# A change to a kernel

A Trainium2 kernel in raw Bass. Each change is traced through the code before it is run; then its result is given, and at the end why.

## The inputs

From the reference program:

~~~python
kernel_name = 'mk_metaformer_d1_conv_nchw128_r4_97de3a'
~~~

The reference program's inputs, by name, type and shape:

~~~text
x: float32 [8, 32, 16, 16]
L0_conv_freq_weights: float32 [32]
L0_conv_wq: float32 [32, 32]
L0_conv_bq: float32 [32]
L0_conv_wk: float32 [32, 32]
L0_conv_bk: float32 [32]
L0_conv_wv: float32 [32, 32]
L0_conv_bv: float32 [32]
L0_conv_wo: float32 [32, 32]
L0_conv_bo: float32 [32]
L0_ffn_gate_w: float32 [16, 32]
L0_ffn_gate_b: float32 [16]
L0_ffn_weight1: float32 [16, 33, 128]
L0_ffn_weight2: float32 [16, 129, 32]
~~~

## The kernel

This version passes the check below. Lines that stand in the diff are not repeated here, as marked.

~~~python
from contextlib import ExitStack
import numpy as np
import concourse.bass as bass
from concourse import mybir
B, C, H, W = 8, 32, 16, 16
N = H * W
GROUPS = 2
B4 = B // GROUPS
P = B4 * C
HALF = N // 2
# ... lines 11 to 27 stand in the diff
        out[name] = slice(at, at + width)
        at += width
# ... lines 30 to 37 stand in the diff
            where, width = columns(cols)
            tile = sb(name, [P, width])
            return tile, {k: tile[:, s] for k, s in where.items()}
        norm_tile, nw = unpack("norm_tile", NORM_COLS)
        proj_tile, pw = unpack("proj_tile", PROJ_COLS)
        gate_tile, gw = unpack("gate_tile", GATE_COLS)
        ffn_tile, fw = unpack("ffn_tile", FFN_COLS)
        ident = pw["ident"]
        x_sb = sb("x_sb", [P, GROUPS, N])
        eps = sb("eps", [P, 2])
        sq = sb("sq", [P, GROUPS, N])
        log_var = sb("log_var", [P, GROUPS, N])
        rstd = sb("rstd", [P, GROUPS, N])
        y = sb("y", [P, GROUPS, N])
# ... lines 52 to 65 stand in the diff
        ones_row = sb("ones_row", [1, N])
        top = sb("top", [P, K])
        neg_top = sb("neg_top", [P, 1])
        marked = sb("marked", [P, N])
        chosen = sb("chosen", [P, N])
        gexp = sb("gexp", [P, N])
        gsum = sb("gsum", [P, 1])
        grcp = sb("grcp", [P, 1])
        gprob = sb("gprob", [P, N])
        gprobT = sb("gprobT", [P, 2, P])
# ... lines 76 to 105 stand in the diff
        xc_done, sq_done, var_done = sem("xc_done"), sem("sq_done"), sem("var_done")
        log_done, rstd_done, y_done = sem("log_done"), sem("rstd_done"), sem("y_done")
        wvo_done, wvo_copied = sem("wvo_done"), sem("wvo_copied")
# ... lines 109 to 116 stand in the diff
        mark_done, chosen_done, gexp_done = sem("mark_done"), sem("chosen_done"), sem("gexp_done")
        grcp_done, gprob_done = sem("grcp_done"), sem("gprob_done")
        tok_done, tok_copied, gpT_done, gpT_copied = sem("tok_done"), sem("tok_copied"), sem("gpT_done"), sem("gpT_copied")
        pool_done, pool_copied, stack_done, stack_copied = sem("pool_done"), sem("pool_copied"), sem("stack_done"), sem("stack_copied")
        hid_done, gelu_done, eo_done, eo_copied = sem("hid_done"), sem("gelu_done"), sem("eo_done"), sem("eo_copied")
        tiled_done, tiled_copied, scat_done = sem("tiled_done"), sem("tiled_copied"), sem("scat_done")
        result_done, stored = sem("result_done"), sem("stored")
        x_cm = x.rearrange("(g b) c h w -> g (b c) (h w)", g=GROUPS)
        out_cm = out.rearrange("(g b) c h w -> g (b c) (h w)", g=GROUPS)
        block = ctx.enter_context(nc.Block())
        @block.sync
# ... lines 128 to 146 stand in the diff
            for g in range(GROUPS):
                act.wait_ge(var_done, g + 1)
                nc.scalar.activation(log_var[:, g, :], var_ps[g], ACT.Ln, bias=eps[:, 0:1]).then_inc(log_done, 1)
                act.wait_ge(log_done, g + 1)
                nc.scalar.activation(rstd[:, g, :], log_var[:, g, :], ACT.Exp, scale=-0.5).then_inc(rstd_done, 1)
# ... lines 152 to 202 stand in the diff
                                               ALU.mult, ALU.mult).then_inc(y_done, 1)
            for g in range(GROUPS):
# ... lines 205 to 251 stand in the diff
                                           ALU.mult, ALU.mult).then_inc(gprob_done, 1)
            dve.wait_ge(gpT_done, 1)
            nc.vector.tensor_copy(gprobT[:, :, :], gpT_ps).then_inc(gpT_copied, 1)
            dve.wait_ge(pool_done, 1)
            nc.vector.tensor_tensor(pooled[:, :], pool_ps, gw["own_batch"], ALU.mult).then_inc(pool_copied, 1)
            dve.wait_ge(stack_done, 1)
            nc.vector.tensor_tensor(pooled_bd[:, :, :, :], stack_ps,
# ... lines 259 to 267 stand in the diff
                dve.wait_ge(scat_done, g + 1)
                nc.vector.tensor_tensor(result[:, g, :], scat_ps[g], t[:, g, :], ALU.add).then_inc(result_done, 1)
# ... lines 270 to 301 stand in the diff
                        if g and h == 0:
                            pe.wait_ge(exp_done, 2 * (b4 + 1))
                        rows = slice(C * b4, C * (b4 + 1))
                        s = mm(score_ps[b4][:, h, :], q[rows, g, h * HALF:(h + 1) * HALF], k[rows, g, :],
                               start=True, stop=True)
# ... lines 307 to 335 stand in the diff
                if b >= 1:
# ... lines 337 to 349 stand in the diff
                last = mm(logit_ps, gw["gate"][:, g * P:(g + 1) * P], tn[:, g, :],
                          start=False, stop=(g == GROUPS - 1))
            last.then_inc(logit_done, 1)
            for g in range(GROUPS):
                for h in range(2):
                    last = nc.tensor.transpose(tok_ps[:, g, h, :], tn[:, g, h * HALF:(h + 1) * HALF], ident)
            last.then_inc(tok_done, 1)
            pe.wait_ge(gprob_done, 1)
            for h in range(2):
                last = nc.tensor.transpose(gpT_ps[:, h, :], gprob[:, h * HALF:(h + 1) * HALF], ident)
            last.then_inc(gpT_done, 1)
            pe.wait_ge(gpT_copied, 1)
            pe.wait_ge(tok_copied, 1)
            for g in range(GROUPS):
                rows = slice(g * B4 * E, (g + 1) * B4 * E)
                for h in range(2):
                    last = mm(pool_ps[:, rows], tn_tok[:, g, h, :], gprobT[:, h, rows],
                              start=(h == 0), stop=(h == 1))
            last.then_inc(pool_done, 1)
            pe.wait_ge(pool_copied, 1)
# ... lines 370 to 375 stand in the diff
                          pooled_bd[:, j, :, :].rearrange("p b e -> p (b e)"),
# ... lines 377 to 389 stand in the diff
                   start=True, stop=True).then_inc(scat_done, 1)
def block_diagonal(w):
    r, c = w.shape
    d = np.zeros((B4, r, B4, c), w.dtype)
    for b4 in range(B4):
        d[b4, :, b4, :] = w
    return d.reshape(B4 * r, B4 * c)
def packed(cols, parts):
    where, width = columns(cols)
    a = np.zeros((P, width), np.float32)
    for name, part in parts.items():
        a[0:part.shape[0], where[name]] = part
    return a
def kernel(x, L0_conv_freq_weights, L0_conv_wq, L0_conv_bq, L0_conv_wk, L0_conv_bk, L0_conv_wv, L0_conv_bv,
           L0_conv_wo, L0_conv_bo, L0_ffn_gate_w, L0_ffn_gate_b, L0_ffn_weight1, L0_ffn_weight2):
    import concourse.bacc as bacc
    from concourse.bass_utils import run_bass_kernel_spmd
    f = lambda a: np.asarray(a)
    eye = np.eye(C, dtype=np.float32)
    average = block_diagonal(np.full((C, C), 1.0 / C, np.float32))
    per_channel = lambda a: np.tile(f(a), B4).reshape(P, 1)
    row = np.arange(P)
    gate = np.zeros((P, GROUPS, GROUPS, B4 * E), np.float32)
    for g in range(GROUPS):
        gate[:, g, g, :] = block_diagonal(f(L0_ffn_gate_w).T)
    slot = np.zeros((E4, C, J, B, E4), np.float32)
    for e4 in range(E4):
        slot[e4, :, :, :, e4] = 1.0
    expert = np.zeros((J, E4, J, B, E4), np.float32)
    for e in range(E):
        expert[e // E4, e % E4, e // E4, :, e % E4] = 1.0
    w1, w2 = f(L0_ffn_weight1), f(L0_ffn_weight2)
    arrays = {
        "x": np.ascontiguousarray(f(x)),
        "norm_pack": packed(NORM_COLS, {
            "center": np.eye(P, dtype=np.float32) - average, "average": average,
            "freq": per_channel(L0_conv_freq_weights), "bq": per_channel(L0_conv_bq),
            "bk": per_channel(L0_conv_bk), "bv": per_channel(L0_conv_bv), "bo": per_channel(L0_conv_bo)}),
        "proj_pack": packed(PROJ_COLS, {
            "wq": block_diagonal(f(L0_conv_wq).T), "wk": block_diagonal(f(L0_conv_wk).T),
            "wv": block_diagonal(f(L0_conv_wv)), "wo": block_diagonal(f(L0_conv_wo).T),
            "ident": np.eye(P, dtype=np.float32)}),
        "gate_pack": packed(GATE_COLS, {
            "gate": gate.reshape(P, GROUPS * P), "gate_b": np.tile(f(L0_ffn_gate_b), B).reshape(1, P),
            "own_batch": (row[:, None] // C == (row[None, :] // E) % B4).astype(np.float32),
            "stack": np.tile(eye, (B4, B4)),
            "own_slot": slot.reshape(P, P),
            "own_rows": (row[:, None] // E == np.arange(GROUPS * P)[None, :] // C).astype(np.float32)}),
        "ffn_pack": packed(FFN_COLS, {
# ... lines 439 to 445 stand in the diff
    out = nc.dram_tensor("out", (B, C, H, W), F32, kind="ExternalOutput").ap()
    build(nc, *args, out)
    r = run_bass_kernel_spmd(nc, [arrays], core_ids=[0])
    return r.results[0]["out"]
~~~

## The check

Each version is built for the chip and then run in the instruction-level simulator with its race detector on. The run must end, and the outputs must be finite and agree with the reference within bounds. A version can fail by a data race, a semaphore race, a deadlock, NaN or inf, wrong values, a read of memory that it has not written, or a refusal by the build. The simulator fills memory that was never written with NaN and refuses most reads of bytes that still belong to an earlier tile.

## Change 1, to the kernel above

~~~diff
--- before.py
+++ after.py
@@ -11,17 +11,22 @@
 E, K, HID = 16, 8, 128
 E4 = P // C
 J = E // E4
+START_WARM = 6
 LN_C_EPS, LN_T_EPS = 1e-6, 1e-5
 SCALE = float(C) ** -0.5
+P_SCALE = 4096.0
+PARTS = 3
 NOT_A_LOGIT = float(np.finfo(np.float32).min)
 F32 = mybir.dt.float32
+BF16 = mybir.dt.bfloat16
+F16 = mybir.dt.float16
 ALU = mybir.AluOpType
 ACT = mybir.ActivationFunctionType
 AX = mybir.AxisListType
 NORM_COLS = {"center": P, "average": P, "freq": 1, "bq": 1, "bk": 1, "bv": 1, "bo": 1}
 PROJ_COLS = {"wq": P, "wk": P, "wv": P, "wo": P, "ident": P}
 GATE_COLS = {"gate": GROUPS * P, "gate_b": P, "own_batch": P, "stack": P, "own_slot": P, "own_rows": GROUPS * P}
-FFN_COLS = {"w1": J * HID, "w2": E * C, "b1": HID, "expert_of": P, "b2": E, "tiled_ident": GROUPS * P}
+FFN_COLS = {"w1": J * HID, "w2": E * C, "b1": HID, "expert_of": P, "row_expert": P, "b2": C, "tiled_ident": GROUPS * P}
 def columns(cols):
     at, out = 0, {}
     for name, width in cols.items():
@@ -30,8 +35,8 @@
     return out, at
 def build(nc, x, norm_pack, proj_pack, gate_pack, ffn_pack, out):
     with ExitStack() as ctx:
-        def sb(name, shape):
-            return ctx.enter_context(nc.sbuf_tensor(name, shape, F32))
+        def sb(name, shape, dtype=F32):
+            return ctx.enter_context(nc.sbuf_tensor(name, shape, dtype))
         def sem(name):
             return ctx.enter_context(nc.semaphore(name))
         def unpack(name, cols):
@@ -52,14 +57,19 @@
         q = sb("q", [P, GROUPS, N])
         k = sb("k", [P, GROUPS, N])
         wvo = sb("wvo", [P, P])
-        bv_wide = sb("bv_wide", [P, HALF])
-        v = sb("v", [P, GROUPS, 2, P])
+        bias_out = sb("bias_out", [P, 1])
+        x_bias = sb("x_bias", [P, GROUPS, N])
+        v = sb("v", [P, GROUPS, 2, B4, C])
+        v_rest = sb("v_rest", [P, GROUPS, 2, B4, C])
+        v_parts = sb("v_parts", [P, GROUPS, 2, B4, PARTS, C], BF16)
         neg_max = sb("neg_max", [P, B, 2])
         row_sum = sb("row_sum", [P, B, 2])
         row_rcp = sb("row_rcp", [P, B, 2])
         expd = sb("expd", [P, 3, 2, N])
-        probs = sb("probs", [P, 3, 2, N])
-        probsT = sb("probsT", [P, 2, 2, N])
+        p_hi = sb("p_hi", [P, 2, 2, N], F16)
+        p_lo = sb("p_lo", [P, 2, 2, N], F16)
+        attn_sum = sb("attn_sum", [P, GROUPS, 2, B4, C])
+        attn = sb("attn", [P, GROUPS, 2, B4, C])
         t = sb("t", [P, GROUPS, N])
         tn = sb("tn", [P, GROUPS, N])
         tn_tok = sb("tn_tok", [P, GROUPS, 2, P])
@@ -76,30 +86,34 @@
         pooled = sb("pooled", [P, P])
         pooled_bd = sb("pooled_bd", [P, J, B, E4])
         hidden = sb("hidden", [P, J, B, E4])
-        ffn_out = sb("ffn_out", [C, B, E])
+        ffn_out = sb("ffn_out", [P, B, J, E4])
         ffn_bd = sb("ffn_bd", [P, GROUPS * P])
         result = sb("result", [P, GROUPS, N])
+        warm = sb("warm", [P, 1], BF16)
         bank = [ctx.enter_context(nc.psum_tensor(f"bank{i}", [P, 512], F32)) for i in range(8)]
         xc_ps = [bank[6][:, 0:N], bank[7][:, 0:N]]
         var_ps = [bank[4][:, 0:N], bank[5][:, 0:N]]
         q_ps = [bank[6][:, 0:N], bank[7][:, 0:N]]
         k_ps = [bank[4][:, 0:N], bank[5][:, 0:N]]
         wvo_ps = bank[3][:, 0:P]
-        v_ps = [bank[2][:, 0:2 * P], bank[3][:, 0:2 * P]]
+        bias_ps = bank[3][:, P:P + 1]
+        v_ps = [bank[2][:, 0:2 * P], bank[5][:, 0:2 * P]]
         score_ps = [bank[i][:, :].rearrange("p (h m) -> p h m", h=2) for i in range(B4)]
         turn_ps = [bank[4 + i][:, :].rearrange("p (h n) -> p h n", h=2) for i in range(2)]
-        attn_ps = [bank[6][:, 0:N], bank[7][:, 0:N]]
-        xc2_ps = [bank[0][:, 0:N], bank[1][:, 0:N]]
-        var2_ps = [bank[2][:, 0:N], bank[3][:, 0:N]]
+        attn_ps = [bank[6 + i][:, 0:4 * PARTS * C].rearrange("p (b h s) -> p b h s", b=2, h=2) for i in range(2)]
+        back_ps = [bank[0][:, 0:N], bank[2][:, 0:N]]
+        xc2_ps = [bank[1][:, 0:N], bank[3][:, 0:N]]
+        var2_ps = [bank[0][:, 0:N], bank[2][:, 0:N]]
         logit_ps = bank[4][:, 0:N]
         tok_ps = bank[0][:, :].rearrange("p (g h c) -> p g h c", g=GROUPS, h=2)
         gpT_ps = bank[5][:, 0:2 * P].rearrange("p (h r) -> p h r", h=2)
         pool_ps = bank[2][:, 0:P]
         stack_ps = bank[3][:, 0:P].rearrange("p (b j e) -> p j b e", b=B, j=J)
         hid_ps = bank[4][:, 0:P]
-        eo_ps = bank[5][0:C, 0:P]
+        eo_ps = bank[5][:, 0:P]
         tiled_ps = bank[6][:, 0:GROUPS * P]
         scat_ps = [bank[0][:, 0:N], bank[1][:, 0:N]]
+        warm_ps = bank[7]
         x_in = [sem(f"x_in{g}") for g in range(GROUPS)]
         norm_in, proj_in, gate_in, ffn_in = sem("norm_in"), sem("proj_in"), sem("gate_in"), sem("ffn_in")
         ready = sem("ready")
@@ -109,8 +123,10 @@
         qp_done, kp_done, vp_done = sem("qp_done"), sem("kp_done"), sem("vp_done")
         q_done, k_done, v_done = sem("q_done"), sem("k_done"), sem("v_done")
         score_done, max_done, exp_done = sem("score_done"), sem("max_done"), sem("exp_done")
-        rcp_done, probs_done = sem("rcp_done"), sem("probs_done")
-        turn_done, turned, attn_done = sem("turn_done"), sem("turned"), sem("attn_done")
+        rcp_done, bias_done = sem("rcp_done"), sem("bias_done")
+        turn_done, hi_done, lo_done, attn_done = sem("turn_done"), sem("hi_done"), sem("lo_done"), sem("attn_done")
+        split_step, split_done, x_bias_done = sem("split_step"), sem("split_done"), sem("x_bias_done")
+        summed, scaled, back_done = sem("summed"), sem("scaled"), sem("back_done")
         t_done, xc2_done, sq2_done, var2_done = sem("t_done"), sem("xc2_done"), sem("sq2_done"), sem("var2_done")
         log2_done, rstd2_done, tn_done = sem("log2_done"), sem("rstd2_done"), sem("tn_done")
         logit_done, top_done, neg_done = sem("logit_done"), sem("top_done"), sem("neg_done")
@@ -128,19 +144,34 @@
         def _(sp):
             sp.dma_start(x_sb[:, 0, :], x_cm[0]).then_inc(x_in[0], 16)
             sp.dma_start(x_sb[:, 1, :], x_cm[1]).then_inc(x_in[1], 16)
+            sp.dma_start(proj_tile[:, :], proj_pack).then_inc(proj_in, 16)
             sp.dma_start(gate_tile[:, :], gate_pack).then_inc(gate_in, 16)
+            sp.dma_start(ffn_tile[:, :], ffn_pack).then_inc(ffn_in, 16)
             sp.wait_ge(result_done, 1)
             sp.dma_start(out_cm[0], result[:, 0, :]).then_inc(stored, 16)
-            sp.wait_ge(result_done, 2)
-            sp.dma_start(out_cm[1], result[:, 1, :]).then_inc(stored, 16)
             sp.wait_ge(stored, 16 * GROUPS)
+        @block.gpsimd
+        def _(pool):
+            def step(ins, n):
+                ins.then_inc(split_step, 1)
+                pool.wait_ge(split_step, n)
+            pool.wait_ge(bias_done, 1)
+            pool.wait_ge(x_in[0], 16)
+            pool.wait_ge(x_in[1], 16)
+            for g in range(GROUPS):
+                pool.wait_ge(v_done, g + 1)
+                part = [v_parts[:, g, :, :, s, :] for s in range(PARTS)]
+                step(nc.gpsimd.tensor_copy(part[0], v[:, g]), 3 * g + 1)
+                step(nc.gpsimd.tensor_tensor(v_rest[:, g], v[:, g], part[0], ALU.subtract), 3 * g + 2)
+                step(nc.gpsimd.tensor_copy(part[1], v_rest[:, g]), 3 * g + 3)
+                nc.gpsimd.tensor_tensor(part[2], v_rest[:, g], part[1], ALU.subtract).then_inc(split_done, 1)
+            nc.gpsimd.tensor_scalar(x_bias[:, :, :], x_sb[:, :, :], bias_out[:, :], 1.0, ALU.add,
+                                    ALU.mult).then_inc(x_bias_done, 1)
         @block.scalar
         def _(act):
             act.dma_start(norm_tile[:, :], norm_pack).then_inc(norm_in, 16)
-            act.dma_start(proj_tile[:, :], proj_pack).then_inc(proj_in, 16)
-            act.dma_start(ffn_tile[:, :], ffn_pack).then_inc(ffn_in, 16)
             nc.scalar.preload_act_table_set("natural_log_exp_and_others")
-            act.wait_ge(ready, 1)
+            act.wait_ge(ready, 3)
             for g in range(GROUPS):
                 act.wait_ge(xc_done, g + 1)
                 nc.scalar.activation(sq[:, g, :], xc_ps[g], ACT.Square).then_inc(sq_done, 1)
@@ -152,51 +183,63 @@
             for g in range(GROUPS):
                 act.wait_ge(kp_done, g + 1)
                 nc.scalar.activation(k[:, g, :], k_ps[g], ACT.Identity, bias=nw["bk"]).then_inc(k_done, 1)
+            for g in range(GROUPS):
+                act.wait_ge(vp_done, g + 1)
+                nc.scalar.copy(v[:, g].rearrange("p h b c -> p (h b c)"), v_ps[g]).then_inc(v_done, 1)
             def exponentials(b):
                 act.wait_ge(max_done, b + 1)
                 if b >= 3:
-                    act.wait_ge(probs_done, b - 2)
+                    act.wait_ge(turn_done, b - 2)
                 for h in range(2):
                     nc.scalar.activation(expd[:, b % 3, h, :], score_ps[b % B4][:, h, :], ACT.Exp,
                                          bias=neg_max[:, b, h:h + 1],
                                          accum_out=row_sum[:, b, h:h + 1]).then_inc(exp_done, 1)
-            def evacuate_turned(b):
+            def high_part(b):
                 act.wait_ge(turn_done, b + 1)
                 if b >= 2:
                     act.wait_ge(attn_done, b - 1)
-                nc.scalar.copy(probsT[:, b % 2, :, :], turn_ps[b % 2]).then_inc(turned, 1)
-            for b in range(B + 1):
-                if b < B:
-                    exponentials(b)
-                if b >= 1:
-                    evacuate_turned(b - 1)
-            for g in range(GROUPS):
+                nc.scalar.activation(p_hi[:, b % 2], turn_ps[b % 2], ACT.Identity,
+                                     scale=P_SCALE).then_inc(hi_done, 1)
+            def square(g):
                 act.wait_ge(xc2_done, g + 1)
                 nc.scalar.activation(sq[:, g, :], xc2_ps[g], ACT.Square).then_inc(sq2_done, 1)
+            def inverse_deviation(g):
                 act.wait_ge(var2_done, g + 1)
                 nc.scalar.activation(log_var[:, g, :], var2_ps[g], ACT.Ln, bias=eps[:, 1:2]).then_inc(log2_done, 1)
                 act.wait_ge(log2_done, g + 1)
                 nc.scalar.activation(rstd[:, g, :], log_var[:, g, :], ACT.Exp, scale=-0.5).then_inc(rstd2_done, 1)
+            for b in range(B + 1):
+                if b < B:
+                    exponentials(b)
+                if b == B - 1:
+                    square(0)
+                if b >= 1:
+                    high_part(b - 1)
+            inverse_deviation(0)
+            square(1)
+            inverse_deviation(1)
             act.wait_ge(neg_done, 1)
+            act.wait_ge(mark_done, 1)
             nc.scalar.activation(gexp[:, :], logit_ps, ACT.Exp, bias=neg_top[:, :],
                                  accum_out=gsum[:, :]).then_inc(gexp_done, 1)
-            nc.scalar.preload_act_table(ACT.Gelu)
             act.wait_ge(tok_done, 1)
             nc.scalar.copy(tn_tok[:, :, :, :], tok_ps).then_inc(tok_copied, 1)
+            nc.scalar.preload_act_table(ACT.Gelu)
             act.wait_ge(hid_done, 1)
             nc.scalar.activation(hidden[:, :, :, :].rearrange("p j b e -> p (j b e)"), hid_ps,
                                  ACT.Gelu).then_inc(gelu_done, 1)
+            act.wait_ge(result_done, 2)
+            act.dma_start(out_cm[1], result[:, 1, :]).then_inc(stored, 16)
         @block.vector
         def _(dve):
-            nc.vector.memset(eps[:, 0:1], LN_C_EPS)
+            nc.vector.memset(warm[:, :], 0.0).then_inc(ready, 1)
+            nc.vector.memset(eps[:, 0:1], LN_C_EPS).then_inc(ready, 1)
             nc.vector.memset(eps[:, 1:2], LN_T_EPS).then_inc(ready, 1)
             nc.vector.memset(ones_row[:, :], 1.0).then_inc(ready, 1)
-            nc.vector.memset(bv_wide[:, :], 0.0).then_inc(ready, 1)
-            dve.wait_ge(norm_in, 16)
-            dve.wait_ge(ready, 3)
-            nc.vector.tensor_scalar(bv_wide[:, :], bv_wide[:, :], nw["bv"], None, ALU.add).then_inc(ready, 1)
             dve.wait_ge(wvo_done, 1)
             nc.vector.tensor_copy(wvo[:, :], wvo_ps).then_inc(wvo_copied, 1)
+            dve.wait_ge(norm_in, 16)
+            nc.vector.tensor_scalar(bias_out[:, :], bias_ps, nw["bo"], None, ALU.add).then_inc(bias_done, 1)
             for g in range(GROUPS):
                 dve.wait_ge(rstd_done, g + 1)
                 nc.vector.scalar_tensor_tensor(y[:, g, :], xc_ps[g], nw["freq"], rstd[:, g, :],
@@ -205,47 +248,66 @@
                 dve.wait_ge(qp_done, g + 1)
                 nc.vector.tensor_scalar(q[:, g, :], q_ps[g], nw["bq"], SCALE, ALU.add,
                                         ALU.mult).then_inc(q_done, 1)
-                dve.wait_ge(vp_done, g + 1)
-                nc.vector.tensor_copy(v[:, g, :, :].rearrange("p h c -> p (h c)"), v_ps[g]).then_inc(v_done, 1)
             def row_maxima(b):
                 dve.wait_ge(score_done, b + 1)
                 nc.vector.tensor_reduce(neg_max[:, b, :], score_ps[b % B4], AX.X, ALU.max,
                                         negate=True).then_inc(max_done, 1)
-            def normalise(b):
-                dve.wait_ge(exp_done, 2 * (b + 1))
-                nc.vector.reciprocal(row_rcp[:, b, :], row_sum[:, b, :]).then_inc(rcp_done, 1)
-                dve.wait_ge(rcp_done, b + 1)
-                if b >= 3:
-                    dve.wait_ge(turn_done, b - 2)
-                nc.vector.tensor_scalar(probs[:, b % 3, 0, :], expd[:, b % 3, 0, :],
-                                        row_rcp[:, b, 0:1], None, ALU.mult)
-                nc.vector.tensor_scalar(probs[:, b % 3, 1, :], expd[:, b % 3, 1, :],
-                                        row_rcp[:, b, 1:2], None, ALU.mult).then_inc(probs_done, 1)
+            def low_part(b):
+                dve.wait_ge(hi_done, b + 1)
+                nc.vector.scalar_tensor_tensor(p_lo[:, b % 2].rearrange("p m n -> p (m n)"),
+                                               turn_ps[b % 2].rearrange("p m n -> p (m n)"), P_SCALE,
+                                               p_hi[:, b % 2].rearrange("p m n -> p (m n)"),
+                                               ALU.mult, ALU.subtract).then_inc(lo_done, 1)
+            def combine(pair):
+                g, bs = 2 * pair // B4, slice(2 * pair % B4, 2 * pair % B4 + 2)
+                batches = slice(2 * pair, 2 * pair + 2)
+                dve.wait_ge(exp_done, 4 * (pair + 1))
+                nc.vector.reciprocal(row_rcp[:, batches, :], row_sum[:, batches, :]).then_inc(rcp_done, 1)
+                dve.wait_ge(attn_done, 2 * (pair + 1))
+                for b in range(2):
+                    ins = nc.vector.tensor_reduce(attn_sum[:, g, :, bs.start + b, :],
+                                                  attn_ps[pair % 2][:, b].rearrange("p h (s c) -> p h c s", s=PARTS),
+                                                  AX.X, ALU.add)
+                ins.then_inc(summed, 1)
+                dve.wait_ge(summed, pair + 1)
+                dve.wait_ge(rcp_done, pair + 1)
+                for b in range(2):
+                    ins = nc.vector.tensor_tensor(
+                        attn[:, g, :, bs.start + b, :], attn_sum[:, g, :, bs.start + b, :],
+                        row_rcp[:, 2 * pair + b, :].unsqueeze(2).to_broadcast([P, 2, C]), ALU.mult)
+                ins.then_inc(scaled, 1)
             def add_residual(g):
-                dve.wait_ge(attn_done, B4 * (g + 1))
-                nc.vector.scalar_tensor_tensor(t[:, g, :], attn_ps[g], nw["bo"], x_sb[:, g, :],
-                                               ALU.add, ALU.add).then_inc(t_done, 1)
+                dve.wait_ge(back_done, g + 1)
+                dve.wait_ge(x_bias_done, 1)
+                nc.vector.scalar_tensor_tensor(t[:, g, :], back_ps[g], 1.0 / P_SCALE, x_bias[:, g, :],
+                                               ALU.mult, ALU.add).then_inc(t_done, 1)
+            def normalise(g):
+                dve.wait_ge(rstd2_done, g + 1)
+                nc.vector.tensor_tensor(tn[:, g, :], xc2_ps[g], rstd[:, g, :], ALU.mult).then_inc(tn_done, 1)
             row_maxima(0)
             for b in range(B):
                 if b + 1 < B:
                     row_maxima(b + 1)
-                normalise(b)
-            add_residual(0)
-            dve.wait_ge(rstd2_done, 1)
-            nc.vector.tensor_tensor(tn[:, 0, :], xc2_ps[0], rstd[:, 0, :], ALU.mult).then_inc(tn_done, 1)
+                low_part(b)
+                if b in (3, 5):
+                    combine((b - 3) // 2)
+                if b == 6:
+                    add_residual(0)
+                    combine(2)
+            normalise(0)
+            combine(3)
             add_residual(1)
-            dve.wait_ge(rstd2_done, 2)
-            nc.vector.tensor_tensor(tn[:, 1, :], xc2_ps[1], rstd[:, 1, :], ALU.mult).then_inc(tn_done, 1)
+            normalise(1)
             dve.wait_ge(logit_done, 1)
             nc.vector.max(top[:, :], logit_ps).then_inc(top_done, 1)
             dve.wait_ge(top_done, 1)
             nc.vector.tensor_scalar(neg_top[:, :], top[:, 0:1], -1.0, None, ALU.mult).then_inc(neg_done, 1)
-            dve.wait_ge(gexp_done, 1)
             nc.vector.match_replace(marked[:, :], top[:, :], logit_ps, NOT_A_LOGIT).then_inc(mark_done, 1)
-            nc.vector.reciprocal(grcp[:, :], gsum[:, :]).then_inc(grcp_done, 1)
             dve.wait_ge(mark_done, 1)
             nc.vector.tensor_scalar(chosen[:, :], marked[:, :], NOT_A_LOGIT, None,
                                     ALU.is_equal).then_inc(chosen_done, 1)
+            dve.wait_ge(gexp_done, 1)
+            nc.vector.reciprocal(grcp[:, :], gsum[:, :]).then_inc(grcp_done, 1)
             dve.wait_ge(chosen_done, 1)
             dve.wait_ge(grcp_done, 1)
             nc.vector.scalar_tensor_tensor(gprob[:, :], gexp[:, :], grcp[:, :], chosen[:, :],
@@ -259,9 +321,10 @@
                                     gw["own_slot"].rearrange("p (j b e) -> p j b e", j=J, b=B),
                                     ALU.mult).then_inc(stack_copied, 1)
             dve.wait_ge(eo_done, 1)
-            nc.vector.tensor_tensor(ffn_out[:, :, :], eo_ps.rearrange("o (e b) -> o b e", b=B),
-                                    fw["b2"][0:C, :].unsqueeze(1).to_broadcast([C, B, E]),
-                                    ALU.add).then_inc(eo_copied, 1)
+            nc.vector.tensor_tensor(ffn_out[:, :, :, :].rearrange("p b j e -> p j b e"),
+                                    eo_ps.rearrange("p (j b e) -> p j b e", j=J, b=B),
+                                    gw["own_slot"].rearrange("p (j b e) -> p j b e", j=J, b=B),
+                                    ALU.mult).then_inc(eo_copied, 1)
             dve.wait_ge(tiled_done, 1)
             nc.vector.tensor_tensor(ffn_bd[:, :], tiled_ps, gw["own_rows"], ALU.mult).then_inc(tiled_copied, 1)
             for g in range(GROUPS):
@@ -270,32 +333,41 @@
         @block.tensor
         def _(pe):
             mm = nc.tensor.matmul
+            def keep_warm(n):
+                for _ in range(n):
+                    mm(warm_ps[:, :], warm[:, :].to_broadcast([P, P]), warm[:, :].to_broadcast([P, 512]),
+                       start=True, stop=True)
+            pe.wait_ge(ready, 1)
+            keep_warm(START_WARM)
             pe.wait_ge(norm_in, 16)
             for g in range(GROUPS):
                 pe.wait_ge(x_in[g], 16)
                 mm(xc_ps[g], nw["center"], x_sb[:, g, :], start=True, stop=True).then_inc(xc_done, 1)
             pe.wait_ge(proj_in, 16)
+            mm(bias_ps, pw["wo"], nw["bv"], start=True, stop=True)
             mm(wvo_ps, pw["wv"], pw["wo"], start=True, stop=True).then_inc(wvo_done, 1)
             for g in range(GROUPS):
                 pe.wait_ge(sq_done, g + 1)
                 mm(var_ps[g], nw["average"], sq[:, g, :], start=True, stop=True).then_inc(var_done, 1)
-            pe.wait_ge(ready, 4)
-            pe.wait_ge(wvo_copied, 1)
             for g in range(GROUPS):
                 pe.wait_ge(y_done, g + 1)
                 mm(q_ps[g], pw["wq"], y[:, g, :], start=True, stop=True).then_inc(qp_done, 1)
                 mm(k_ps[g], pw["wk"], y[:, g, :], start=True, stop=True).then_inc(kp_done, 1)
-                for h in range(2):
-                    vh = v_ps[g][:, h * P:(h + 1) * P]
-                    mm(vh, y[:, g, h * HALF:(h + 1) * HALF], wvo[:, :], start=True, stop=False)
-                    last = mm(vh, bv_wide[:, :], pw["wo"], start=False, stop=True)
+            def values(g):
+                pe.wait_ge(wvo_copied, 1)
+                if g == 1:
+                    pe.wait_ge(k_done, 2)
+                for h in range(2):
+                    last = mm(v_ps[g][:, h * P:(h + 1) * P], y[:, g, h * HALF:(h + 1) * HALF], wvo[:, :],
+                              start=True, stop=True)
                 last.then_inc(vp_done, 1)
             def scores(pair):
                 g = 2 * pair // B4
                 pe.wait_ge(q_done, g + 1)
                 pe.wait_ge(k_done, g + 1)
                 if pair == 1:
-                    pe.wait_ge(v_done, 2)
+                    pe.wait_ge(v_done, 1)
+                    pe.wait_ge(bias_done, 1)
                 for h in range(2):
                     for b in (2 * pair, 2 * pair + 1):
                         b4 = b % B4
@@ -307,29 +379,48 @@
                         if h == 1:
                             s.then_inc(score_done, 1)
             def turn(b):
-                pe.wait_ge(probs_done, b + 1)
+                pe.wait_ge(exp_done, 2 * (b + 1))
+                if b == 1:
+                    pe.wait_ge(v_done, 2)
                 if b >= 2:
-                    pe.wait_ge(turned, b - 1)
+                    pe.wait_ge(lo_done, b - 1)
                 for h in range(2):
                     for m in range(2):
                         last = nc.tensor.transpose(turn_ps[b % 2][:, m, h * HALF:(h + 1) * HALF],
-                                                   probs[:, b % 3, h, m * HALF:(m + 1) * HALF], ident)
+                                                   expd[:, b % 3, h, m * HALF:(m + 1) * HALF], ident)
                 last.then_inc(turn_done, 1)
             def attend(b):
-                g, b4 = b // B4, b % B4
-                pe.wait_ge(turned, b + 1)
-                cols = slice(C * b4, C * (b4 + 1))
-                for m in range(2):
-                    last = mm(attn_ps[g][cols, :], v[:, g, m, cols], probsT[:, b % 2, m, :],
-                              start=(m == 0), stop=(m == 1))
+                g, b4, pair = b // B4, b % B4, b // 2
+                if b % B4 == 0:
+                    pe.wait_ge(split_done, g + 1)
+                if b % 2 == 0 and pair >= 2:
+                    pe.wait_ge(summed, pair - 1)
+                pe.wait_ge(lo_done, b + 1)
+                for h in range(2):
+                    terms = [(part, m) for m in range(2) for part in (p_hi, p_lo)]
+                    for i, (part, m) in enumerate(terms):
+                        last = mm(attn_ps[pair % 2][:, b % 2, h, :],
+                                  part[:, b % 2, m, h * HALF:(h + 1) * HALF],
+                                  v_parts[:, g, m, b4].rearrange("p s c -> p (s c)"),
+                                  start=(i == 0), stop=(i == len(terms) - 1))
                 last.then_inc(attn_done, 1)
+            def turn_back(g):
+                pe.wait_ge(scaled, 2 * (g + 1))
+                pe.wait_ge(exp_done, 2 * B4 + 2 * (1 if g == 0 else 3))
+                for h in range(2):
+                    last = nc.tensor.transpose(back_ps[g][:, h * HALF:(h + 1) * HALF],
+                                               attn[:, g, h].rearrange("p b c -> p (b c)"), ident)
+                last.then_inc(back_done, 1)
             def centre(g):
                 pe.wait_ge(t_done, g + 1)
+                pe.wait_ge(exp_done, 2 * B4 + 2 * (2 if g == 0 else 4))
                 mm(xc2_ps[g], nw["center"], t[:, g, :], start=True, stop=True).then_inc(xc2_done, 1)
             def variance(g):
                 pe.wait_ge(sq2_done, g + 1)
                 mm(var2_ps[g], nw["average"], sq[:, g, :], start=True, stop=True).then_inc(var2_done, 1)
             scores(0)
+            values(0)
+            values(1)
             scores(1)
             for b in range(B):
                 turn(b)
@@ -337,13 +428,18 @@
                     attend(b - 1)
                 if b in (1, 3):
                     scores(b // 2 + 2)
+                if b == 6:
+                    turn_back(0)
+                if b == 7:
+                    centre(0)
             attend(B - 1)
-            pe.wait_ge(exp_done, 2 * B)
-            centre(0)
             variance(0)
+            turn_back(1)
             centre(1)
             variance(1)
             pe.wait_ge(gate_in, 16)
+            pe.wait_ge(ready, 4)
+            pe.wait_ge(lo_done, B)
             mm(logit_ps, gw["gate_b"][0:1, :], ones_row[:, :], start=True, stop=False)
             for g in range(GROUPS):
                 pe.wait_ge(tn_done, g + 1)
@@ -370,6 +466,8 @@
             mm(bank[3][:, 0:P], gw["stack"], pooled[:, :], start=True, stop=True).then_inc(stack_done, 1)
             pe.wait_ge(ffn_in, 16)
             mm(hid_ps, fw["b1"][0:E, :], fw["expert_of"][0:E, :], start=True, stop=False, skip_group_check=True)
+            mm(tiled_ps, fw["row_expert"][0:E, :], fw["b2"][0:E, :].unsqueeze(1).to_broadcast([E, B, C]),
+               start=True, stop=False)
             pe.wait_ge(stack_copied, 1)
             for j in range(J):
                 last = mm(hid_ps[:, j * B * E4:(j + 1) * B * E4], fw["w1"][:, j * HID:(j + 1) * HID],
@@ -377,13 +475,14 @@
                           start=False, stop=(j == J - 1), skip_group_check=True)
             last.then_inc(hid_done, 1)
             pe.wait_ge(gelu_done, 1)
-            for e in range(E):
-                last = mm(eo_ps[:, e * B:(e + 1) * B], fw["w2"][:, e * C:(e + 1) * C],
-                          hidden[:, e // E4, :, e % E4], start=True, stop=True)
+            for j in range(J):
+                cols = slice(j * B * E4, (j + 1) * B * E4)
+                last = mm(eo_ps[:, cols], fw["w2"][:, j * P:(j + 1) * P],
+                          hidden[:, j, :, :].rearrange("p b e -> p (b e)"), start=True, stop=True)
             last.then_inc(eo_done, 1)
             pe.wait_ge(eo_copied, 1)
-            mm(tiled_ps, ffn_out[:, :, :].rearrange("o b e -> o (b e)"), fw["tiled_ident"][0:C, :],
-               start=True, stop=True).then_inc(tiled_done, 1)
+            mm(tiled_ps, ffn_out[:, :, :, :].rearrange("p b j e -> p (b j e)"), fw["tiled_ident"],
+               start=False, stop=True).then_inc(tiled_done, 1)
             pe.wait_ge(tiled_copied, 1)
             for g in range(GROUPS):
                 mm(scat_ps[g], ffn_bd[:, g * P:(g + 1) * P], gprob[:, :],
@@ -439,7 +538,8 @@
             "w1": w1[:, 0:C, :].reshape(J, E4, C, HID).transpose(1, 2, 0, 3).reshape(P, J * HID),
             "w2": w2[:, 0:HID, :].transpose(1, 0, 2).reshape(HID, E * C),
             "b1": w1[:, C, :], "expert_of": expert.reshape(E, P),
-            "b2": w2[:, HID, :].T, "tiled_ident": np.tile(eye, (1, B))}),
+            "row_expert": np.tile(np.eye(E, dtype=np.float32), (1, B)),
+            "b2": w2[:, HID, :], "tiled_ident": np.tile(eye, (E4, B))}),
     }
     nc = bacc.Bacc("TRN2", target_bir_lowering=False, num_devices=1)
     args = [nc.dram_tensor(n, a.shape, F32, kind="ExternalInput").ap() for n, a in arrays.items()]
~~~

### Trace

1. Hunks in order.
- Constants: `START_WARM`, `P_SCALE`, `PARTS`, BF16, F16; `FFN_COLS` gains `row_expert`, and `b2` becomes C wide. `sb` takes a dtype.
- SBUF: `bv_wide`, `probs`, `probsT` go; `bias_out`, `x_bias`, `v_rest`, `v_parts`, `p_hi`, `p_lo`, `attn_sum`, `attn`, `warm` come; `ffn_out` is [P,B,J,E4].
- PSUM: `bias_ps` bank 3, `v_ps` banks 2 and 5, `attn_ps` 6/7, `back_ps` 0/2, `xc2_ps` 1/3, `var2_ps` 0/2, `warm_ps` 7.
- Semaphores: `probs_done` and `turned` go; `bias_done`, `hi_done`, `lo_done`, `split_*`, `x_bias_done`, `summed`, `scaled`, `back_done` come.
- sync: proj and ffn loads move here; the second store moves to scalar. gpsimd: new block that splits v.
- scalar: v copies, `high_part`, `square`, `inverse_deviation`, `square(0)` inside the loop.
- vector: `low_part`, `combine`, reordered residuals; `own_slot` mask on `eo_ps`.
- tensor: warm-up, `values`, `attend` with PARTS, `turn_back`, `centre(0)` in the loop, `row_expert` bias, merged w2 matmuls.
- host: `row_expert`, `b2`, `tiled_ident`.

2. Start. `ready` is incremented by four vector memsets: warm 1, eps 2 and 3, ones_row 4. PE waits 1 before reading `warm`, ACT waits 3 before eps, PE waits 4 before `ones_row`. All increments come from one in-order engine. These counts match.

3. Bank 3 early. `mm(bias_ps, ...)` then `mm(wvo_ps, ...)`, each start=True. Does the second start destroy the bias column? The Trainium skill's PSUM page says `first_mm` clears bits and not data, so column P survives. The increment is on the later matmul, and the TensorE page says matmuls complete in program order. Before scores(1) rewrites bank 3, PE has waited for `wvo_copied` 1 and `bias_done` 1. Bank 2 is covered by `v_done` 1.

4. Bias algebra. Previously `bv_wide` times wo was added to every v row. Now bias_out = wo^T bv + bo, added through `x_bias`. Softmax rows sum to 1 after `row_rcp`, so the bias appears once. The factor 4096 is undone by `1.0 / P_SCALE`. Values agree.

5. `v_ps[1]` in bank 5 follows `k_ps[1]`: `values(1)` waits `k_done` 2. turn(1) writes bank 5 and waits `v_done` 2. turn(0) writes bank 4 after scores(0) and values(1) saw `k_done`. Ordered.

6. gpsimd: `split_step` counts 1, 2, 3 for g=0 and 4, 5, 6 for g=1, each waited before the dependent step. It reads only SBUF. `x_bias` follows `bias_done` and both `x_in`. attend(0) waits `split_done` 1 and attend(4) waits 2. Each source is written before its read.

7. Slot rotation. `expd[b%3]`: exponentials(3) waits `turn_done` 1, so turn(0) has read slot 0. `p_hi[b%2]`: high_part(2) waits `attn_done` 1. low_part(2) waits `hi_done` 3, which lies behind that wait. turn(2) waits `lo_done` 1, after which both readers of bank 4 are finished. attend(4) waits `summed` 1 for bank 6; attend(6) waits `summed` 2 for bank 7. No overwrite is open.

8. Shapes. `attn_ps`: 4*3*32 = 384 columns within 512. Stationary [128,128] F16, moving [128,96] BF16, output [128,96]. The Trainium skill does not say whether two different 16-bit dtypes may be mixed; this remains a small residual risk. Exponentials are at most 1, so 4096 fits F16.

9. Freed score banks. turn_back(0) waits `exp_done` 8+2 = 10, so batch 4 has left bank 0. centre(0) waits 12, batch 5, bank 1. turn_back(1) waits 14, batch 6, bank 2. centre(1) waits 16, bank 3. The counts correspond.

10. Now progress, since every engine's loop was rearranged. Can the three loops run to the end? First trip: ACT runs exponentials(0), then at b=1 exponentials(1) and high_part(0), which needs `turn_done` 1. PE has issued turn(0) after `exp_done` 2. DVE low_part(0) needs `hi_done` 1. PE at b=1 runs turn(1), needing `exp_done` 4 (ACT issues exponentials(1) before high_part(0)), then attend(0), needing `lo_done` 1. It moves.

11. Middle trip, b=5. PE: turn(5) waits `exp_done` 12 and `lo_done` 4; attend(4) waits `lo_done` 5 and `summed` 1. DVE has done low_part(3) and combine(0), which needed `attn_done` 2 from attend(1) at PE trip 2. ACT at b=5 does exponentials(5), high_part(4). DVE at b=5 runs low_part(5), then combine(1), needing `attn_done` 4 from attend(3) at PE trip 4. It moves.

12. Trip 6. ACT: exponentials(6), high_part(5), giving `hi_done` 6. PE: turn(6), attend(5) after `lo_done` 6, turn_back(0) after `scaled` 2 and `exp_done` 10. `back_done` reaches 1. PE proceeds to turn(7).

13. Trip 7 on ACT, B-1 = 7. The code is `exponentials(b)`, then `if b == B - 1: square(0)`, then `high_part(b - 1)`. So square(0) precedes high_part(6). At this point `hi_done` is 6, from high_part(0) to high_part(5). square(0) begins with `act.wait_ge(xc2_done, 1)`.

14. Who raises `xc2_done`? Only centre. centre(0) stands in PE trip 7 after turn(7) and attend(6). attend(6) does `pe.wait_ge(lo_done, 7)`. The seventh `lo_done` is low_part(6), which does `dve.wait_ge(hi_done, 7)`. The seventh `hi_done` is high_part(6), queued on ACT behind square(0). That closes a ring: ACT waits for PE, PE for DVE, DVE for ACT.

15. Is there an escape through another order? centre(0) also waits `t_done` 1, from add_residual(0), which DVE issues at b=6 after `low_part(b)`. low_part(6) again needs `hi_done` 7. So even with attend(6) disregarded, the residual that feeds centre(0) is behind the same low_part. Waits block an engine's own stream, no other instruction increments `hi_done`, and each high_part adds one. The ring does not depend on timing.

16. Remaining places. `tiled_ps` in bank 6 opens with start=True, stop=False after all attention reads, and nothing else starts a group in bank 6 before the closing matmul. `row_expert` with broadcast `b2` gives [128,256], matching. `eo_ps` columns (j b e) masked by `own_slot` keep the partition's own e4, and tiling eye over E4 sums the slots. `logit_ps` in bank 4 waits `lo_done` 8. DVE's match_replace and ACT's gexp both read it, but ACT waits `mark_done`, so no bank collision arises.

17. Weighing: no race, unwritten read or value fault was found ahead of trip 7. The mixed F16/BF16 matmul is a slight build doubt. The ring square(0) → centre(0) → attend(6)/add_residual(0) → low_part(6) → high_part(6) → square(0) is met on every schedule. The forecast is a hang with ACT on `xc2_done`, PE on `lo_done` 7 and DVE on `hi_done` 7.

Verdict before the run: it deadlocks (chance of passing: 2 in 100).

### Result

The version deadlocked.

~~~text
DeadlockException: Deadlock detected!
simulate(): machine quiescent with 23 timeline(s) still parked — deadlock:
  Core 0: DVE waits for ACT, ACT waits for PE, PE waits for DVE.
  Core 0: DVE is stuck at I-245 (TensorScalarPtr, kernel.py:257): hi_done (Sem127
~~~

## Trying a fix

Step 14 found it: DVE's stuck `hi_done` wait is low_part(6), wanting count 7 from high_part(6), queued behind `square(0)`; the message's engine ring is the same, and its text is cut after Sem127. The repair must put high_part(6) first while `square(0)` stays in the loop.

~~~diff
--- before.py
+++ after.py
@@ -212,8 +212,8 @@
                 if b < B:
                     exponentials(b)
+                if b >= 1:
+                    high_part(b - 1)
                 if b == B - 1:
                     square(0)
-                if b >= 1:
-                    high_part(b - 1)
             inverse_deviation(0)
             square(1)
~~~

high_part(6) now needs only `turn_done` 7 and `attn_done` 5, both reached by PE trip 6. low_part(6), add_residual(0), attend(6) and centre(0) then follow, so `square(0)` gets its count. high_part(7) stays behind `square(0)`, yet centre(0) needs neither `hi_done` 8 nor `lo_done` 8. No count, bank or space changes. The tail, first reached now, and the F16 by BF16 matmul are the remaining risks. Chance of passing: 90 in 100.

The patched version passed the check.

The run confirms that the reordered loop, with its F16 by BF16 matmuls, and the tail behind it pass the check; the patched version was not run on a chip. The swap cures the ring and keeps `square(0)` inside the loop. It gives up only the place of `square(0)` ahead of `high_part(6)`; `high_part(7)` still follows it. The change's other hunks ran together, so none is proven alone.

## Why change 1 failed

The rule that decides the case comes from the code: a wait blocks its engine's later instructions, so an engine may not wait on a result that depends on an increment it issues only later.

Before the change, ACT's loop held only `exponentials` and `evacuate_turned`, and the second normalisation's squares came after it. No wait on `xc2_done` could then stand ahead of work that the attention loop still needed.

A chip would hang too. The Trainium skill's page "Debugging Trainium Hangs" names an unsatisfiable set of semaphore waits as a cause, though no chip run is shown.

The trace in hindsight. The forecast was right, and by the real cause. Steps 13 and 14 decided it, and step 15 rightly found the second path through `add_residual(0)`. Recounted, step 12 holds: `hi_done` stands at 6, and `turn_back(0)` gets `scaled` 2 and `exp_done` 10. `turn(7)` is also satisfied, by `exp_done` 16 and `lo_done` 6, so PE does reach `attend(6)`.

The open doubt of step 8, F16 against BF16 in one matmul, is settled for the build and simulator by the patched version, which keeps it; on a chip it is not run.

To carry over. When a later stage's instruction is hoisted into an engine's software-pipelined loop, follow its wait back through the other engines at that trip. Check that nothing on the way needs an increment that this engine issues only after the hoisted instruction.
